# A change to a kernel

A Trainium2 kernel in raw Bass. Each change is traced through the code before it is run; then its result is given, and at the end why.

## The inputs

The reference program's inputs, by name, type and shape:

~~~text
x: float32 [8, 128, 256]
ctx_2048: float32 [8, 128, 256]
L0_ffn_Wg: float32 [704, 256]
L0_ffn_Wu: float32 [704, 256]
L0_ffn_Wd: float32 [256, 704]
L0_ffn_Wr: float32 [8, 256]
L0_ffn_Ag: float32 [8, 16, 256]
L0_ffn_Bg: float32 [8, 704, 16]
L0_ffn_Au: float32 [8, 16, 256]
L0_ffn_Bu: float32 [8, 704, 16]
L0_ffn_Ad: float32 [8, 16, 704]
L0_ffn_Bd: float32 [8, 256, 16]
~~~

## The kernel

This version passes the check below. Parts that the changes do not touch are left out, as marked.

~~~python
from contextlib import ExitStack
import concourse.bass as bass
from concourse import mybir
F32 = mybir.dt.float32
F32R = mybir.dt.float32r
I32 = mybir.dt.int32
U32 = mybir.dt.uint32
ALU = mybir.AluOpType
ACT = mybir.ActivationFunctionType
AX = mybir.AxisListType
B, R, D = 8, 128, 256
H, HD = 8, 16
SCALE = float(HD) ** -0.5
F = 704
E, RANK = 8, 16
LORA = 2.0
EPS = 1e-5
NT = B * R
KD = D // 128
MT = (F + 127) // 128
TAIL = F - (MT - 1) * 128
C = 512
NC = NT // C
TC = C // 128
ORDER = [0, 2, 4, 6, 1, 3, 5, 7]
NQ = 3
NH = 4
LAG = 3
MAXROW = 96
RSQRT_SEED = 0x5F3759DF
RSQRT_STEPS = 12
PIECES = [("wr", KD * E), ("ag", KD * 128), ("au", KD * 128), ("wg", KD * MT * 128), ("wu", KD * (MT - 1) * 128),
          ("bg", MT * 128), ("bu", MT * 128), ("wd", MT * D), ("ad", MT * 128), ("bd", D)]
AT = {}
NW = 0
# ... lines 36 to 38 left out
WPARTS = 8
WP = NW // WPARTS
STACK_Q, STACK_K = (0, 0, 1), (0, 1, 0)
def parts_to(name):
    return -(-(AT[name] + dict(PIECES)[name]) // WP)
def xattn_lora_ffn_kernel(nc, x, ctx_in, ctxT, weights, sel, out):
# ... lines 45 to 48 left out
    scratch = nc.dram_tensor("scratch", [B, 4, R, D], F32, kind="Internal").ap()
    with ExitStack() as ctx:
        def sb(name, shape, dt=F32, to=None):
            return (to or ctx).enter_context(nc.sbuf_tensor(name, shape, dt))
        def sem(name):
            return ctx.enter_context(nc.semaphore(name))
        bank = [ctx.enter_context(nc.psum_tensor(f"bank{i}", [128, 512], F32)) for i in range(8)]
        S_BANK, ST_BANK, MAX_BANK, UZ_BANK = [bank[0], bank[1], bank[7]], bank[2:4], bank[4], bank[5:7]
        GU_BANK, O_BANK, D_BANK = [bank[0:2], bank[2:4]], bank[4:6], bank[6:8]
        LOGIT_BANK = [bank[4], bank[7]]
        Z_BANK = [[bank[0], bank[1]], [bank[3], bank[3]]]
        MASK_BANK = [[bank[4], bank[7], bank[4], bank[7]], [bank[3]] * 4]
# ... lines 61 to 80 left out
        Q = sb("Q", [128, NQ, H, D], F32R, to=att)
        K = sb("K", [128, NQ, H, D], F32R, to=att)
        V = sb("V", [128, 2, 2, H, 32], to=att)
        ones = sb("ones", [128, 2, 32], to=att)
        P = sb("P", [128, H, 2, D], to=att)
# ... lines 86 to 153 left out
        w_lo_done = sem("w_lo_done")
        ln2_stat = sem("ln2_stat")
        ln2_step = sem("ln2_step")
        xn_done = sem("xn_done")
        xT_ready = sem("xT_ready")
# ... lines 159 to 188 left out
        def W(part, name, at_col, n):
            a = AT[name] + at_col
            return (w_hi, w_lo)[part][:, a:a + n]
        PASSES = [(0, 0), (1, 0), (0, 1)]
        STAGES = [(m, kind) for m0 in range(0, MT, 2) for kind in range(3) for m in (m0, m0 + 1)]
        NS = len(STAGES)
        READ, CHOSEN, SELECTED = 2, 12, 18
        def group(b):
            return min(b, 2) if b < 4 else 3
        def repeated(i):
            return sels[:, i, :, :].rearrange("p t (e a) -> p (t e) a", a=1).to_broadcast([128, TC * E, RANK])
        def wide_out(i):
            return wide[:, i, :, :, :].rearrange("p t e r -> p (t e) r")
        def pair(xT, p):
            return xT[:, :, 256 * p:256 * (p + 1)].rearrange("p k (b t) -> p b k t", b=2)
        def turned(p):
            bk = MAX_BANK if p == 0 else bank[7]
            return bk[:, :].rearrange("p (b k t) -> p b k t", b=2, k=KD)
        @block.sync
        def _(sp):
            def load(dst, src, g, done):
                b0, b1 = ((0, 1), (1, 2), (2, 4), (4, B))[g]
                sp.dma_start(dst[:, b0:b1, :], src[:, b0:b1, :]).then_inc(done[g], 16)
            def write_k(b):
                sp.wait_ge(lo_k, b + 1)
                sp.dma_start(scratch[b, 2:4].rearrange("t p m -> p t m"), split[:, b % 2, 2:4, :].bitcast(F32))\
                    .then_inc(wrote_k[b % 2], 16)
            def write_q(b):
                sp.wait_ge(lo_q, b + 1)
                sp.dma_start(scratch[b, 0:2].rearrange("t p m -> p t m"), split[:, b % 2, 0:2, :].bitcast(F32))\
                    .then_inc(wrote_q[b % 2], 16)
            def stacks(b, buf, half0, halves, wrote, loaded):
                n = b % NQ
                if b >= NQ:
                    sp.wait_ge(st_ready, H * (b - NQ + 1))
                elif b == 0:
                    sp.wait_ge(c_zero0k if buf is K else c_zero0q, 1)
                else:
                    sp.wait_ge(c_zero, 2 * b)
                sp.wait_ge(wrote[b % 2], 16 * (b // 2 + 1))
                for i, half in enumerate(halves):
                    sp.dma_start(buf[HD * i:HD * (i + 1), n, :, :].bitcast(F32),
                                 scratch[b, half0 + half].rearrange("(h d) m -> d h m", d=HD)).then_inc(loaded[n], 16)
            def stack_k(b):
                stacks(b, K, 2, STACK_K, wrote_k, k_loaded)
                if 0 < b < NQ:
                    sp.wait_ge(c_sel, 1)
                    sp.dma_start(K[MAXROW:MAXROW + 16, b, :, :].bitcast(F32), K[MAXROW:MAXROW + 16, 0, :, :].bitcast(F32))\
                        .then_inc(s_sel[b], 16)
            def stack_q(b):
                stacks(b, Q, 0, STACK_Q, wrote_q, q_loaded)
            def load_weights(w):
                if w >= 2:
                    sp.wait_ge(w_lo_done, w - 1)
                sp.dma_start(w_raw[:, w % 2, :], weights[:, w * WP:(w + 1) * WP]).then_inc(s_w[w], 16)
# ... lines 244 to 284 left out
        def _(pool):
            def zero(buf, n, done):
                pool.memset(buf[:, n, :, :].bitcast(U32), 0).then_inc(done, 1)
            def low_k(b):
                if b >= 2:
                    pool.wait_ge(wrote_k[b % 2], 16 * (b // 2))
                pool.wait_ge(hi_k, b + 1)
                pool.tensor_tensor(split[:, b % 2, 3, :], c_sb[:, b, :], split[:, b % 2, 2, :].bitcast(F32),
                                   ALU.subtract).then_inc(lo_k, 1)
            def low_q(b):
                if b >= 2:
                    pool.wait_ge(wrote_q[b % 2], 16 * (b // 2))
                pool.wait_ge(hi_q, b + 1)
                pool.tensor_tensor(split[:, b % 2, 1, :], qf[:, b % 2, :], split[:, b % 2, 0, :].bitcast(F32),
                                   ALU.subtract).then_inc(lo_q, 1)
            def values(b):
                r = b % 2
                pool.wait_ge(s_ctxT[min(b // 2, 1)], 16)
                if b == 0:
                    pool.wait_ge(c_vzero, 1)
                if b >= 2:
                    pool.wait_ge(uz_done, 2 * (b - 1))
                src = ct_sb[:, b, :, :].rearrange("p k (g t c) -> p k g t c", t=2, c=HD)
                dst = V[:, r, :, :, :].rearrange("p k (g t) c -> p k g t c", t=2)
                pool.tensor_copy(dst[:, :, :, 0, 0:16], src[:, :, :, 0, :])
                pool.tensor_copy(dst[:, :, :, 1, 16:32], src[:, :, :, 1, :]).then_inc(v_ready, 1)
            def residual(b):
                pool.wait_ge(at_done, b + 1)
                if b == 0:
                    pool.wait_ge(c_sel, 1)
                pool.tensor_tensor(x1[:, b, :], x_sb[:, b, :], at[:, b % 2, :], ALU.add).then_inc(x1_done, 1)
            def low_w(w):
                cols = slice(w * WP, (w + 1) * WP)
                pool.wait_ge(w_hi_done, w + 1)
                pool.tensor_tensor(w_lo[:, cols], w_raw[:, w % 2, :], w_hi[:, cols].bitcast(F32),
                                   ALU.subtract).then_inc(w_lo_done, 1)
            def widen(c):
                pool.wait_ge(r_step, SELECTED * c + SELECTED)
                if c >= 1:
                    pool.wait_ge(mask_ready, 4 * c)
                for i in (2, 3):
                    pool.tensor_scalar(wide_out(i), repeated(i), LORA, None, ALU.mult).then_inc(wide_rest, 1)
            zero(Q, 0, c_zero0q)
            pool.memset(ident[:, :], 0.0).then_inc(c_ident, 1)
# ... lines 329 to 367 left out
        def _(act):
            def high_k(b):
                act.wait_ge(s_ctx[group(b)], 16)
                if b >= 2:
                    act.wait_ge(wrote_k[b % 2], 16 * (b // 2))
                act.activation(split[:, b % 2, 2, :], c_sb[:, b, :], ACT.Copy).then_inc(hi_k, 1)
            def high_q(b):
                if b >= 2:
                    act.wait_ge(wrote_q[b % 2], 16 * (b // 2))
                act.wait_ge(qf_ready, b + 1)
                act.activation(split[:, b % 2, 0, :], qf[:, b % 2, :], ACT.Copy).then_inc(hi_q, 1)
            def high_w(w):
                act.wait_ge(s_w[w], 16)
                act.activation(w_hi[:, w * WP:(w + 1) * WP], w_raw[:, w % 2, :], ACT.Copy).then_inc(w_hi_done, 1)
            def max_rows(b):
                act.wait_ge(mt_ready, b + 1)
                if b >= 2:
                    act.wait_ge(rows_loaded[b % 2], 16 * (b // 2))
                act.activation(mx_rows[:, b % 2, :], MAX_BANK[0:16, 0:D], ACT.Copy).then_inc(mt_copied, 1)
                act.wait_ge(mt_copied, b + 1)
                if b >= NQ:
                    act.wait_ge(st_ready, H * (b - NQ + 1))
                act.dma_start(Q[MAXROW:MAXROW + 16, b % NQ, :, :].bitcast(F32),
                              mx_rows[:, b % 2, :].bitcast(F32).rearrange("p (a m) -> p a m", a=1).to_broadcast([16, H, D]))\
                    .then_inc(rows_loaded[b % 2], 16)
            def exp(b, i):
                n = H * b + i
                act.wait_ge(st_ready, n + 1)
                if n >= H:
                    act.wait_ge(uz_done, n // 4 - 1)
                act.activation(P[:, n % H, :, :], ST_BANK[n % 2][:, :], ACT.Exp, scale=SCALE).then_inc(exp_done, 1)
            def high_x(p):
                act.wait_ge(xT_ready, p + 1)
                act.activation(pair(xT_hi, p), turned(p), ACT.Copy).then_inc(xT_hi_done, 1)
            def copy_logits(c):
                act.wait_ge(lT_ready, c + 1)
                if c >= 1:
                    act.wait_ge(logits_ready, c)
                act.activation(lT[:, :], LOGIT_BANK[c][0:E, :], ACT.Copy).then_inc(lT_copied, 1)
            def copy_z(c, j):
                act.wait_ge(z_ready, 2 * c + j + 1)
                if c >= 1:
                    act.wait_ge(z_masked, 4 * c)
                act.activation(z_raw[:, j, :], Z_BANK[c][j][:, :], ACT.Copy).then_inc(z_copied, 1)
            def exp_logits(c):
                act.wait_ge(r_step, SELECTED * c + READ)
                if c >= 1:
                    act.wait_ge(r_step, SELECTED * c)
                act.activation(pr[:, :, :], lg[:, :, :], ACT.Exp).then_inc(r_exp, 1)
            def high_z(c, k):
                act.wait_ge(z_masked, 4 * c + k + 1)
                act.activation(z_hi[:, c, k // 2, k % 2, :], z[:, k // 2, k % 2, :], ACT.Copy).then_inc(z_hi_done, 1)
            def copy_mask(c, k):
                act.wait_ge(mask_ready, 4 * c + 2 + k + 1)
                act.activation(weight_mask[:, c, k, :], MASK_BANK[c][2 + k][:, :], ACT.Copy).then_inc(mask_copied, 1)
            def gate(n):
                m, kind = STAGES[n % NS]
                p = TAIL if m == MT - 1 else 128
                act.wait_ge(gu_ready, n + 1)
                if n >= 2:
                    act.wait_ge(hid_done, n - 1)
                act.activation(silu[0:p, n % 2, :], GU_BANK[m % 2][0][0:p, :], ACT.Silu).then_inc(silu_done, 1)
            def high_h(n):
                m, kind = STAGES[n % NS]
                p = TAIL if m == MT - 1 else 128
                act.wait_ge(hid_done, n + 1)
                if n >= NH:
                    act.wait_ge(down_done, n - NH + 1)
                act.activation(h_hi[0:p, n % NH, :], hid[0:p, n % 3, :], ACT.Copy).then_inc(h_hi_done, 1)
            def high_a(c, o):
                n = 2 * c + o
                act.wait_ge(low_sum, n + 1)
                if c >= 1:
                    act.wait_ge(o_ready, 2 * c)
                half = slice(o * C // 2, (o + 1) * C // 2)
                act.activation(a_hi[:, half], low[:, 0, half], ACT.Copy).then_inc(a_hi_done, 1)
            high_k(0)
            high_k(1)
            high_q(0)
            act.wait_ge(c_zero0k, 1)
            act.wait_ge(s_sel[0], 16)
            act.activation(K[MAXROW:MAXROW + 16, 0, :, :], sel_sb[MAXROW:MAXROW + 16, :, :], ACT.Copy).then_inc(c_sel, 1)
            high_k(2)
            high_q(1)
            high_q(2)
            high_k(3)
            max_rows(0)
            high_q(3)
            for b in range(B):
                if b == B - 1:
                    high_x(1)
                for i in range(H):
                    exp(b, i)
                    if 1 <= b < B - 1 and i == 7:
                        high_w(b - 1)
                    if b == 0 and i == 3:
                        max_rows(1)
                    if i == 5:
                        if 1 <= b < B - 1:
                            max_rows(b + 1)
                        if b + 4 < B:
                            high_k(b + 4)
                            high_q(b + 4)
                    if b == 6 and i == 1:
                        high_x(0)
                    if b == B - 1 and i == 1:
                        copy_logits(0)
                    if b == B - 1 and i == 3:
                        copy_z(0, 0)
                        high_w(b - 1)
                        exp_logits(0)
                    if b == B - 1 and i == 5:
                        copy_z(0, 1)
            high_z(0, 0)
            high_z(0, 1)
            high_w(WPARTS - 1)
            gate(0)
            copy_mask(0, 0)
            high_z(0, 2)
            high_z(0, 3)
            high_h(0)
            gate(1)
            copy_mask(0, 1)
            for n in range(2, NC * NS):
                for step in (high_h, gate) if n in (NS, NC * NS - 1) else (gate, high_h):
                    step(n - (step is high_h))
                if n in (3, 5):
                    high_x(n // 2 + 1)
                if n == 6:
                    copy_logits(1)
                if n == 8:
                    exp_logits(1)
                if n in (12, 13):
                    copy_z(1, n - 12)
                if n == 15:
                    high_z(1, 0)
                    high_z(1, 1)
                if n == 16:
                    high_z(1, 2)
                    high_z(1, 3)
                if n == 17:
                    copy_mask(1, 0)
                if n == 18:
                    copy_mask(1, 1)
                if n == NS + 1:
                    high_a(0, 0)
                    high_a(0, 1)
            high_h(NC * NS - 1)
            high_a(NC - 1, 0)
            high_a(NC - 1, 1)
        @block.tensor
        def _(pe):
            def scores(b, i):
                n, q, h = H * b + i, b % NQ, ORDER[i]
                if i == 0:
                    pe.wait_ge(k_loaded[q], 16 * len(STACK_K) * (b // NQ + 1))
                    pe.wait_ge(q_loaded[q], 16 * len(STACK_Q) * (b // NQ + 1))
                if n >= 3:
                    pe.wait_ge(max_done, n - 2)
                for mh in range(2):
                    mm = pe.matmul(S_BANK[n % 3][:, mh * D:(mh + 1) * D], Q[0:96, q, h, mh * 128:(mh + 1) * 128],
                                   K[0:96, q, h, :], start=True, stop=True)
                mm.then_inc(s_ready, 1)
            def scoresT(b, i):
                n, q, h = H * b + i, b % NQ, ORDER[i]
                if i == 0:
                    if b < NQ:
                        if b == 0:
                            pe.wait_ge(c_sel, 1)
                        else:
                            pe.wait_ge(s_sel[b], 16)
                    pe.wait_ge(rows_loaded[b % 2], 16 * (b // 2 + 1))
                if n >= 2:
                    pe.wait_ge(exp_done, n - 1)
                rows = MAXROW + 16
                for nh in range(2):
                    mm = pe.matmul(ST_BANK[n % 2][:, nh * D:(nh + 1) * D], K[0:rows, q, h, nh * 128:(nh + 1) * 128],
                                   Q[0:rows, q, h, :], start=True, stop=True)
                mm.then_inc(st_ready, 1)
            def max_rows(b):
                pe.wait_ge(mx_lo, b + 1)
                if b >= 1:
                    pe.wait_ge(mt_copied, b)
                if b == B - 1:
                    pe.wait_ge(xT_hi_done, 1)
                    pe.wait_ge(xT_lo_done, 1)
                for mh in range(2):
                    mm = pe.matmul(MAX_BANK[0:16, mh * 128:(mh + 1) * 128],
                                   mx_split[:, b % 2, mh, :, :].bitcast(F32).rearrange("p a h -> p (a h)"),
                                   ident[:, :], start=True, stop=True)
                mm.then_inc(mt_ready, 1)
            def pv(b, s, halves=(0, 1)):
                if halves[0] == 0:
                    pe.wait_ge(exp_done, H * b + 4 * (s + 1))
                uz = UZ_BANK[b % 2]
                if s == 0 and halves[0] == 0:
                    pe.wait_ge(v_ready, b + 1)
                    if b >= 2:
                        pe.wait_ge(at_done, b - 1)
                for nh in halves:
                    for p in range(4):
                        pe.matmul(uz[32 * p:32 * p + 32, 0:D], V[:, b % 2, nh, 2 * p + s, :], P[:, 4 * s + p, nh, :],
                                  start=(s == 0 and nh == 0), stop=(s == 1 and nh == 1), skip_group_check=True)
                    for p in range(4):
                        mm = pe.matmul(uz[32 * p:32 * p + 32, D:2 * D], ones[:, s, :], P[:, 4 * s + p, nh, :],
                                       start=False, stop=(s == 1 and nh == 1), skip_group_check=True)
                if halves[-1] == 1:
                    mm.then_inc(uz_done, 1)
            def turn_x(p):
                pe.wait_ge(xn_done, 2 * p + 2)
                if p == 0:
                    pe.wait_ge(mt_copied, B - 1)
                if p == 1:
                    pe.wait_ge(max_done, H * B)
                if p == 2:
                    pe.wait_ge(mask_copied, 2)
                if p == 3:
                    pe.wait_ge(xT_hi_done, p)
                    pe.wait_ge(xT_lo_done, p)
                for b in (2 * p, 2 * p + 1):
                    for k in range(KD):
                        mm = pe.transpose(turned(p)[:, b % 2, k, :], xn2[:, b % 4, k * 128:(k + 1) * 128], ident[:, :])
                mm.then_inc(xT_ready, 1)
            pe.wait_ge(c_ident, 2)
            pe.wait_ge(c_ones, 2)
            xT = (xT_hi, xT_lo)
            def logits(c):
                pe.wait_ge(xT_hi_done, 2 * c + 2)
                pe.wait_ge(xT_lo_done, 2 * c + 2)
                if c == 0:
                    pe.wait_ge(w_lo_done, parts_to("wr"))
                    pe.wait_ge(mt_copied, B)
                for i, (wp, xp) in enumerate(PASSES):
                    for k in range(KD):
                        mm = pe.matmul(LOGIT_BANK[c][0:E, :], W(wp, "wr", k * E, E), xT[xp][:, k, c * C:(c + 1) * C],
                                       start=(i == 0 and k == 0), stop=(i == 2 and k == KD - 1))
                mm.then_inc(lT_ready, 1)
            def turn_logits(c):
                pe.wait_ge(lT_copied, c + 1)
                for t in range(TC):
                    mm = pe.matmul(LOGIT_BANK[c][:, t * E:(t + 1) * E], lT[:, t * 128:(t + 1) * 128], ident[0:E, 0:E],
                                   start=True, stop=True)
                mm.then_inc(logits_ready, 1)
            def z_rows(c, j):
                if c == 0:
                    pe.wait_ge(w_lo_done, parts_to("au"))
                    pe.wait_ge(max_done, H * B)
                elif j == 0:
                    pe.wait_ge(hid_done, 12)
                else:
                    pe.wait_ge(z_copied, 2 * c + 1)
                for i, (wp, xp) in enumerate(PASSES):
                    for k in range(KD):
                        mm = pe.matmul(Z_BANK[c][j][:, :], W(wp, ("ag", "au")[j], k * 128, 128),
                                       xT[xp][:, k, c * C:(c + 1) * C], start=(i == 0 and k == 0),
                                       stop=(i == 2 and k == KD - 1))
                mm.then_inc(z_ready, 1)
            def masks(c, i):
                if c == 0:
                    if i == 0:
                        pe.wait_ge(r_step, READ)
                    if i >= 2:
                        pe.wait_ge(z_masked, 2 * (i - 1))
                else:
                    if i == 0:
                        pe.wait_ge(z_copied, 2 * c + 2)
                    if i in (1, 2):
                        pe.wait_ge(z_masked, 4 * c + 2 * i)
                    if i == 3:
                        pe.wait_ge(mask_copied, 2 * c + 1)
                if i < 2:
                    pe.wait_ge(wide_first, 2 * c + i + 1)
                else:
                    pe.wait_ge(wide_rest, 2 * c + i - 1)
                for t in range(TC):
                    mm = pe.transpose(MASK_BANK[c][i][:, t * 128:(t + 1) * 128],
                                      wide[:, i, t, :, :].rearrange("p e r -> p (e r)"), ident[:, :])
                mm.then_inc(mask_ready, 1)
            def stage(c, i):
                m, kind = STAGES[i]
                n = NS * c + i
                g, u = GU_BANK[m % 2]
                if n < 2:
                    if n == 0:
                        pe.wait_ge(z_copied, 2)
                        pe.wait_ge(w_lo_done, parts_to("wu"))
                    else:
                        pe.wait_ge(exp_done, H * B)
                else:
                    pe.wait_ge(hid_done, n - 1)
                if c >= 1 and i == 1:
                    pe.wait_ge(mask_copied, 2 * c + 2)
                if n == 2:
                    pe.wait_ge(w_lo_done, parts_to("bu"))
                if i == 2:
                    pe.wait_ge(z_hi_done, 4 * c + 2)
                    pe.wait_ge(z_lo_done, 4 * c + 2)
                if i == 4:
                    pe.wait_ge(z_hi_done, 4 * c + 4)
                    pe.wait_ge(z_lo_done, 4 * c + 4)
                tail = m == MT - 1
                if kind == 0:
                    for wp, xp in PASSES:
                        for k in range(KD):
                            rhs = xT[xp][:, k, c * C:(c + 1) * C]
                            first = (wp, xp, k) == (0, 0, 0)
                            mm = pe.matmul(g[:, :], W(wp, "wg", (k * MT + m) * 128, 128), rhs,
                                           start=first, stop=False, skip_group_check=True)
                            if not tail:
                                mm = pe.matmul(u[:, :], W(wp, "wu", (k * (MT - 1) + m) * 128, 128), rhs,
                                               start=first, stop=False, skip_group_check=True)
                else:
                    for j, (name, to) in enumerate((("bg", g), ("bu", g if tail else u))):
                        for wp, zp in PASSES:
                            mm = pe.matmul(to[:, :], W(wp, name, m * 128, 128), (z_hi, z_lo)[zp][:, c, kind - 1, j, :],
                                           start=False, stop=(kind == 2), skip_group_check=True)
                mm.then_inc(gu_ready, 1)
            def down(c, i):
                m, kind = STAGES[i]
                n = NS * c + i
                s = n % NH
                pe.wait_ge(h_hi_done, n + 1)
                pe.wait_ge(h_lo_done, n + 1)
                if i == 0:
                    if c == 0:
                        pe.wait_ge(mask_copied, 1)
                        pe.wait_ge(at_done, B)
                        pe.wait_ge(w_lo_done, WPARTS)
                    else:
                        pe.wait_ge(y_done, 2 * c)
                if c == 0 and (m, kind) == (0, 2):
                    pe.wait_ge(r_step, SELECTED + READ)
                if c >= 1 and m == 0 and kind > 0:
                    pe.wait_ge(low_done, 3 * (c - 1) + (1, 3)[kind - 1])
                passes = [(0, h_hi), (1, h_hi)] if m == MT - 1 else [(0, h_hi), (1, h_hi), (0, h_lo)]
                for j, (wp, h) in enumerate(passes):
                    if kind == 0:
                        for t in range(TC):
                            mm = pe.matmul(O_BANK[t // 2][:, (t % 2) * D:(t % 2 + 1) * D],
                                           h[:, s, t * 128:(t + 1) * 128], W(wp, "wd", m * D, D),
                                           start=(m == 0 and j == 0 and t % 2 == 0), stop=False, skip_group_check=True)
                    else:
                        mm = pe.matmul(D_BANK[kind - 1][:, :], W(wp, "ad", m * 128, 128), h[:, s, :],
                                       start=(m == 0 and j == 0), stop=(m == MT - 1 and j == len(passes) - 1))
                mm.then_inc(down_done, 1)
            def lora_out(c, o):
                pe.wait_ge(a_hi_done, 2 * c + o + 1)
                for wp, a in ((0, a_hi), (1, a_hi), (0, a_lo)):
                    if a is a_lo:
                        pe.wait_ge(a_lo_done, 2 * c + o + 1)
                    for t in (2 * o, 2 * o + 1):
                        mm = pe.matmul(O_BANK[o][:, (t % 2) * D:(t % 2 + 1) * D], a[:, t * 128:(t + 1) * 128],
                                       W(wp, "bd", 0, D), start=False, stop=True, skip_group_check=True)
                mm.then_inc(o_ready, 1)
            for i in range(H):
                scores(0, i)
            max_rows(0)
            for i in range(H):
                scores(1, i)
            for i in range(H):
                if i == 5:
                    pv(0, 0, (0,))
                scoresT(0, i)
                if i == 3:
                    max_rows(1)
                if i >= 5:
                    scores(2, i - 5)
            scores(2, 3)
            pv(0, 0, (1,))
            for b in range(1, B - 1):
                scoresT(b, 0)
                scores(b + 1, 4)
                scoresT(b, 1)
                scores(b + 1, 5)
                pv(b - 1, 1, (0,))
                if b == 6:
                    turn_x(0)
                scoresT(b, 2)
                scores(b + 1, 6)
                scoresT(b, 3)
                scores(b + 1, 7)
                pv(b - 1, 1, (1,))
                scoresT(b, 4)
                scoresT(b, 5)
                max_rows(b + 1)
                pv(b, 0, (0,))
                for i in (6, 7):
                    scoresT(b, i)
                    if b + 2 < B:
                        scores(b + 2, i - 6)
                if b + 2 < B:
                    scores(b + 2, 2)
                pv(b, 0, (1,))
                if b + 2 < B:
                    scores(b + 2, 3)
            b = B - 1
            turn_x(1)
            for i in range(H):
                scoresT(b, i)
                if i == 1:
                    pv(b - 1, 1)
                    logits(0)
                if i == 2:
                    turn_logits(0)
                if i == 3:
                    z_rows(0, 0)
                if i == 5:
                    z_rows(0, 1)
                    pv(b, 0, (0,))
                    masks(0, 0)
                    masks(0, 1)
                    pv(b, 0, (1,))
            pv(b, 1)
            for i in range(NS):
                stage(0, i)
                if i == 0:
                    masks(0, 2)
                if i == 1:
                    masks(0, 3)
                if i in (3, 5):
                    turn_x(i // 2 + 1)
                if i == 6:
                    logits(1)
                if i == 7:
                    turn_logits(1)
                if i in (12, 13):
                    z_rows(1, i - 12)
                if i == 14:
                    masks(1, 0)
                if i == 17:
                    masks(1, 2)
                if i >= LAG:
                    down(0, i - LAG)
                if i == 15:
                    masks(1, 1)
            for i in range(NS):
                stage(1, i)
                if i == 0:
                    masks(1, 3)
                    for j in range(NS - LAG, NS):
                        down(0, j)
                if i == 3:
                    lora_out(0, 0)
                    lora_out(0, 1)
                if i == 4:
                    down(1, 0)
                if i >= 4:
                    down(1, i - LAG)
            for i in range(NS - LAG, NS):
                down(1, i)
            lora_out(1, 0)
            lora_out(1, 1)
        @block.vector
        def _(dve):
            def low_x(p):
                dve.wait_ge(xT_hi_done, p + 1)
                dve.tensor_tensor(pair(xT_lo, p), turned(p), pair(xT_hi, p).bitcast(F32), ALU.subtract)\
                    .then_inc(xT_lo_done, 1)
            def rsqrt_steps(which, b0, b1, done, before):
                cols = slice(b0, b1)
                v, t, y = nr_v[:, cols], nr_t[:, cols], rstd[:, which, cols]
                steps = [lambda: dve.tensor_scalar(v, mv[:, which, cols, 1], EPS, None, ALU.add),
                         lambda: dve.tensor_scalar(y.bitcast(U32), v.bitcast(U32), 1, None, ALU.logical_shift_right),
                         lambda: dve.tensor_scalar(y.bitcast(I32), y.bitcast(I32), -1, RSQRT_SEED, ALU.mult, ALU.add)]
                for _ in range(3):
                    steps += [lambda: dve.scalar_tensor_tensor(out=t, in0=y, scalar=-0.5, in1=y, op0=ALU.mult, op1=ALU.mult),
                              lambda: dve.tensor_tensor(t, t, v, ALU.mult),
                              lambda: dve.scalar_tensor_tensor(out=y, in0=t, scalar=1.5, in1=y, op0=ALU.add, op1=ALU.mult)]
                assert len(steps) == RSQRT_STEPS
                for n, step in enumerate(steps):
                    if n:
                        dve.wait_ge(done, before + n)
                    step().then_inc(done, 1)
                    yield
                dve.wait_ge(done, before + RSQRT_STEPS)
                yield
            def go_on(steps, n):
                for _ in range(n):
                    next(steps, None)
            def rsqrt(which, b0, b1, done, before):
                for _ in rsqrt_steps(which, b0, b1, done, before):
                    pass
                return before + RSQRT_STEPS
            def normalise(b):
                if b >= 4:
                    dve.wait_ge(xT_ready, (b - 4) // 2 + 1)
                dve.tensor_scalar(xn2[:, b % 4, :], x1[:, b, :], mv[:, 1, b, 0:1], rstd[:, 1, b:b + 1],
                                  ALU.subtract, ALU.mult).then_inc(xn_done, 1)
            def ln1_stats(b):
                dve.wait_ge(s_x[group(b)], 16)
                dve.bn_stats(stats[:, 0, b, :], x_sb[:, b, :]).then_inc(ln_stat, 1)
                dve.wait_ge(ln_stat, 2 * b + 1)
                dve.bn_aggr(mv[:, 0, b, :], stats[:, 0, b, :]).then_inc(ln_stat, 1)
            def q_full(b):
                if b >= 2:
                    dve.wait_ge(lo_q, b - 1)
                dve.tensor_scalar(qf[:, b % 2, :], x_sb[:, b, :], mv[:, 0, b, 0:1], rstd[:, 0, b:b + 1],
                                  ALU.subtract, ALU.mult).then_inc(qf_ready, 1)
            def maxima(b, i):
                n = H * b + i
                dve.wait_ge(s_ready, n + 1)
                if i == 0 and b >= 2:
                    dve.wait_ge(mx_lo, b - 1)
                dve.tensor_reduce(mx[:, b % 2, :, ORDER[i]], S_BANK[n % 3][:, :].rearrange("p (a n) -> p a n", a=2),
                                  AX.X, ALU.max).then_inc(max_done, 1)
            def max_split(b):
                r = b % 2
                dve.wait_ge(max_done, H * (b + 1))
                if b >= 2:
                    dve.wait_ge(mt_ready, b - 1)
                dve.tensor_copy(mx_split[:, r, :, 0, :], mx[:, r, :, :]).then_inc(mx_hi, 1)
                dve.wait_ge(mx_hi, b + 1)
                dve.tensor_tensor(mx_split[:, r, :, 1, :], mx[:, r, :, :], mx_split[:, r, :, 0, :].bitcast(F32),
                                  ALU.subtract).then_inc(mx_lo, 1)
            def norm(b):
                dve.wait_ge(uz_done, 2 * (b + 1))
                dve.reciprocal(rz[:, :], UZ_BANK[b % 2][:, D:2 * D]).then_inc(rz_done, 1)
                dve.wait_ge(rz_done, b + 1)
                if b >= 2:
                    dve.wait_ge(x1_done, b - 1)
                dve.tensor_tensor(at[:, b % 2, :], UZ_BANK[b % 2][:, 0:D], rz[:, :], ALU.mult).then_inc(at_done, 1)
            def ln2_stats(b):
                dve.wait_ge(x1_done, b + 1)
                dve.bn_stats(stats[:, 1, b, :], x1[:, b, :]).then_inc(ln2_stat, 1)
                dve.wait_ge(ln2_stat, 2 * b + 1)
                dve.bn_aggr(mv[:, 1, b, :], stats[:, 1, b, :]).then_inc(ln2_stat, 1)
            step = [0]
            def done(ins, beside=None):
                step[0] += 1
                ins.then_inc(r_step, 1)
                if beside is not None:
                    go_on(beside, 1)
                dve.wait_ge(r_step, step[0])
            def col(i):
                return mcol[:, i, :].rearrange("p (t a) -> p t a", a=1).to_broadcast([128, TC, E])
            def choose(c, beside=None):
                dve.wait_ge(logits_ready, c + 1)
                if c == 0:
                    dve.wait_ge(c_rev, 1)
                else:
                    dve.wait_ge(wide_rest, 2 * c)
                    dve.wait_ge(r_exp, c)
                lgt = LOGIT_BANK[c][:, 0:TC * E].rearrange("p (t e) -> p t e", e=E)
                done(dve.tensor_reduce(mcol[:, 0, :], lgt, AX.X, ALU.max), beside)
                done(dve.tensor_tensor(lg[:, :, :], lgt, col(0), ALU.subtract), beside)
                assert step[0] == SELECTED * c + READ
                done(dve.scalar_tensor_tensor(out=tmp[:, :, :], in0=lg[:, :, :], scalar=0.0, in1=rev[:, :, :],
                                              op0=ALU.is_ge, op1=ALU.mult), beside)
                done(dve.tensor_reduce(mcol[:, 1, :], tmp[:, :, :], AX.X, ALU.max), beside)
                done(dve.tensor_tensor(sels[:, 0, :, :], rev[:, :, :], col(1), ALU.is_equal), beside)
                done(dve.scalar_tensor_tensor(out=lg2[:, :, :], in0=sels[:, 0, :, :], scalar=-3e38, in1=lg[:, :, :],
                                              op0=ALU.mult, op1=ALU.add), beside)
                done(dve.tensor_reduce(mcol[:, 2, :], lg2[:, :, :], AX.X, ALU.max), beside)
                done(dve.tensor_tensor(tmp[:, :, :], lg2[:, :, :], col(2), ALU.is_ge), beside)
                done(dve.tensor_tensor(tmp[:, :, :], tmp[:, :, :], rev[:, :, :], ALU.mult), beside)
                done(dve.tensor_reduce(mcol[:, 3, :], tmp[:, :, :], AX.X, ALU.max), beside)
                done(dve.tensor_tensor(second[:, :, :], rev[:, :, :], col(3), ALU.is_equal), beside)
                done(dve.tensor_tensor(sels[:, 1, :, :], second[:, :, :], sels[:, 0, :, :], ALU.subtract), beside)
                assert step[0] == SELECTED * c + CHOSEN
                if c >= 1:
                    dve.wait_ge(mask_ready, 4 * c)
                for i in range(2):
                    dve.tensor_scalar(wide_out(i), repeated(i), LORA, None, ALU.mult).then_inc(wide_first, 1)
            def weigh(c):
                dve.wait_ge(r_exp, c + 1)
                done(dve.tensor_reduce(mcol[:, 4, :], pr[:, :, :], AX.X, ALU.add))
                done(dve.reciprocal(mcol[:, 5, :], mcol[:, 4, :]))
                done(dve.tensor_tensor(pr[:, :, :], pr[:, :, :], col(5), ALU.mult))
                done(dve.tensor_tensor(sels[:, 2, :, :], pr[:, :, :], sels[:, 0, :, :], ALU.mult))
                done(dve.tensor_tensor(sels[:, 3, :, :], pr[:, :, :], second[:, :, :], ALU.mult))
                done(dve.tensor_copy(mcol[:, 0, :], mcol[:, 5, :]))
                assert step[0] == SELECTED * (c + 1)
            def mask_z(c, d):
                dve.wait_ge(mask_ready, 4 * c + d + 1)
                dve.wait_ge(z_copied, 2 * c + 2)
                if c >= 1:
                    dve.wait_ge(z_hi_done, 4 * c)
                    dve.wait_ge(z_lo_done, 4 * c)
                for j in range(2):
                    dve.tensor_tensor(z[:, d, j, :], z_raw[:, j, :], MASK_BANK[c][d][:, :], ALU.mult).then_inc(z_masked, 1)
            def low_z(c, d):
                for j in range(2):
                    dve.wait_ge(z_hi_done, 4 * c + 2 * d + j + 1)
                    dve.tensor_tensor(z_lo[:, c, d, j, :], z[:, d, j, :], z_hi[:, c, d, j, :].bitcast(F32),
                                      ALU.subtract).then_inc(z_lo_done, 1)
            def gate(n):
                m, kind = STAGES[n % NS]
                tail = m == MT - 1
                p = TAIL if tail else 128
                dve.wait_ge(silu_done, n + 1)
                if n >= 3:
                    dve.wait_ge(h_hi_done, n - 2)
                    dve.wait_ge(h_lo_done, n - 2)
                up = GU_BANK[m % 2][0][64:128, :] if tail else GU_BANK[m % 2][1][:, :]
                dve.tensor_tensor(hid[0:p, n % 3, :], silu[0:p, n % 2, :], up, ALU.mult).then_inc(hid_done, 1)
            def low_h(n):
                m, kind = STAGES[n % NS]
                tail = m == MT - 1
                p = TAIL if tail else 128
                dve.wait_ge(h_hi_done, n + 1)
                dve.wait_ge(hid_done, n + 1)
                to = h_hi[64:128, n % NH, :] if tail else h_lo[:, n % NH, :]
                dve.tensor_tensor(to, hid[0:p, n % 3, :], h_hi[0:p, n % NH, :].bitcast(F32),
                                  ALU.subtract).then_inc(h_lo_done, 1)
            def down_rows0(c):
                dve.wait_ge(down_done, NS * c + NS - 2)
                dve.wait_ge(mask_copied, 2 * c + 2)
                if c >= 1:
                    dve.wait_ge(a_hi_done, 2 * c)
                dve.tensor_tensor(low[:, 0, :], D_BANK[0][:, :], weight_mask[:, c, 0, :], ALU.mult).then_inc(low_done, 1)
            def down_rows1(c, o):
                dve.wait_ge(down_done, NS * (c + 1))
                half = slice(o * C // 2, (o + 1) * C // 2)
                dve.tensor_tensor(low[:, 1, half], D_BANK[1][:, half], weight_mask[:, c, 1, half], ALU.mult)\
                    .then_inc(low_done, 1)
                dve.wait_ge(low_done, 3 * c + o + 2)
                dve.tensor_tensor(low[:, 0, half], low[:, 0, half], low[:, 1, half], ALU.add).then_inc(low_sum, 1)
            def low_a(c, o):
                half = slice(o * C // 2, (o + 1) * C // 2)
                dve.wait_ge(a_hi_done, 2 * c + o + 1)
                if c >= 1:
                    dve.wait_ge(o_ready, 2 * c)
                dve.tensor_tensor(a_lo[:, half], low[:, 0, half], a_hi[:, half].bitcast(F32), ALU.subtract)\
                    .then_inc(a_lo_done, 1)
            def final(c, o):
                dve.wait_ge(o_ready, 2 * c + o + 1)
                if c >= 1:
                    dve.wait_ge(s_out[o], 16 * c)
                b = TC * c + 2 * o
                dve.tensor_tensor(y_sb[:, o, :], x1[:, b:b + 2, :].rearrange("p b d -> p (b d)"), O_BANK[o][:, :],
                                  ALU.add).then_inc(y_done, 1)
            dve.memset(K[:, 0, :, :].bitcast(U32), 0).then_inc(c_zero0k, 1)
            ln1_stats(0)
            dve.wait_ge(ln_stat, 2)
            at_step = rsqrt(0, 0, 1, ln_step, 0)
            q_full(0)
            for b in range(1, 4):
                ln1_stats(b)
            dve.wait_ge(ln_stat, 8)
            at_step = rsqrt(0, 1, 4, ln_step, at_step)
            q_full(1)
            q_full(2)
            for i in range(H):
                maxima(0, i)
            max_split(0)
            q_full(3)
            for i in range(H):
                maxima(1, i)
            max_split(1)
            for b in range(4, B):
                ln1_stats(b)
            dve.wait_ge(ln_stat, 2 * B)
            rsqrt(0, 4, B, ln_step, at_step)
            q_full(4)
            q_full(5)
            for i in range(3):
                maxima(2, i)
            for b in range(1, B - 1):
                if b == 5:
                    dve.wait_ge(ln2_stat, 8)
                ln2 = rsqrt_steps(1, 0, 4, ln2_step, 0) if b == 5 else iter(())
                for i in range(3, H):
                    maxima(b + 1, i)
                    go_on(ln2, 1)
                    if b == 6 and i == 5:
                        low_x(0)
                max_split(b + 1)
                go_on(ln2, 1)
                norm(b - 1)
                if b == 6:
                    normalise(2)
                    normalise(3)
                go_on(ln2, 1)
                if b + 2 < B:
                    for i in range(3):
                        maxima(b + 2, i)
                        go_on(ln2, 1)
                ln2_stats(b - 1)
                if b + 5 < B:
                    q_full(b + 5)
                if b == 5:
                    go_on(ln2, RSQRT_STEPS)
                    normalise(0)
                    normalise(1)
            low_x(1)
            norm(B - 2)
            ln2_stats(B - 2)
            dve.wait_ge(ln2_stat, 2 * (B - 1))
            ln2 = rsqrt_steps(1, 4, B - 1, ln2_step, RSQRT_STEPS)
            choose(0, ln2)
            go_on(ln2, 1)
            weigh(0)
            for b in range(4, B - 1):
                normalise(b)
            mask_z(0, 0)
            mask_z(0, 1)
            norm(B - 1)
            low_z(0, 0)
            gate(0)
            low_z(0, 1)
            low_h(0)
            gate(1)
            ln2_stats(B - 1)
            dve.wait_ge(ln2_stat, 2 * B)
            rsqrt(1, B - 1, B, ln2_step, 2 * RSQRT_STEPS)
            normalise(B - 1)
            for n in range(2, NC * NS):
                if n in (NS, NC * NS - 1):
                    low_h(n - 1)
                gate(n)
                if n == NS + 3:
                    final(0, 0)
                    final(0, 1)
                if n in (14, 15):
                    mask_z(1, n - 14)
                if n not in (NS, NC * NS - 1):
                    low_h(n - 1)
                if n in (3, 5):
                    low_x(n // 2 + 1)
                if n == 7:
                    choose(1)
                if n == 9:
                    weigh(1)
                if n == NS:
                    down_rows0(0)
                if n in (16, 18):
                    low_z(1, n // 2 - 8)
                if n == NS:
                    down_rows1(0, 0)
                    down_rows1(0, 1)
                if n == NS + 1:
                    low_a(0, 0)
                    low_a(0, 1)
            down_rows0(NC - 1)
            low_h(NC * NS - 1)
            for o in range(2):
                down_rows1(NC - 1, o)
            for o in range(2):
                low_a(NC - 1, o)
            for o in range(2):
                final(NC - 1, o)
_OUTS = [((8, 128, 256), "float32")]
def kernel(**inputs):
    import numpy as _np
    import concourse.bacc as _bacc
    from concourse import mybir as _mybir
    from concourse.bass_utils import run_bass_kernel_spmd as _run
    a = {k: _np.ascontiguousarray(v) for k, v in inputs.items()}
    ctx_in = a["ctx_2048"]
    def tiles(m, width):
        k = m.shape[0] // 128
        o = _np.zeros((128, k, width), m.dtype)
        o[:, :, :m.shape[1]] = m.reshape(k, 128, m.shape[1]).transpose(1, 0, 2)
        return o.reshape(128, k * width)
    full, tail = (MT - 1) * 128, TAIL
    wg, wu = a["L0_ffn_Wg"].T, a["L0_ffn_Wu"].T
    wg_l = _np.concatenate([wg, wu[:, full:]], axis=1)
    wu_l = wu[:, :full]
    ag = a["L0_ffn_Ag"].reshape(E * RANK, D).T
    au = a["L0_ffn_Au"].reshape(E * RANK, D).T
    bg = a["L0_ffn_Bg"].transpose(0, 2, 1).reshape(E * RANK, F)
    bu = a["L0_ffn_Bu"].transpose(0, 2, 1).reshape(E * RANK, F)
    pad = _np.zeros((E * RANK, tail), bg.dtype)
    bg_l = _np.concatenate([bg, pad], axis=1)
    bu_l = _np.concatenate([bu[:, :full], pad, bu[:, full:]], axis=1)
    def twice_tail(m):
        return tiles(_np.concatenate([m, m[full:]], axis=0), m.shape[1])
    wd_l = twice_tail(a["L0_ffn_Wd"].T)
    ad_l = twice_tail(a["L0_ffn_Ad"].reshape(E * RANK, F).T)
    bd_l = a["L0_ffn_Bd"].transpose(0, 2, 1).reshape(E * RANK, D)
    parts = {"wg": tiles(wg_l, MT * 128), "wu": tiles(wu_l, (MT - 1) * 128), "ag": tiles(ag, 128), "au": tiles(au, 128),
             "wr": tiles(a["L0_ffn_Wr"].T, E), "bg": bg_l, "bu": bu_l, "wd": wd_l, "ad": ad_l, "bd": bd_l}
    weights = _np.concatenate([parts[name] for name, _ in PIECES], axis=1)
    sel = _np.zeros((2, H, H, D), _np.float32)
    for h in range(H):
        sel[:, h, h, :] = -1.0
    arrays = {
        "x": a["x"], "ctx_in": ctx_in, "ctxT": _np.ascontiguousarray(ctx_in.transpose(0, 2, 1)),
        "weights": _np.ascontiguousarray(weights), "sel": sel.reshape(2 * H, H, D),
    }
    nc = _bacc.Bacc("TRN2", target_bir_lowering=False, num_devices=1)
    args = [nc.dram_tensor(n, v.shape, _mybir.dt.from_np(v.dtype), kind="ExternalInput").ap() for n, v in arrays.items()]
    for i, (shape, dtype) in enumerate(_OUTS):
        args.append(nc.dram_tensor(f"out_{i}", shape, _mybir.dt.from_np(_np.dtype(dtype)), kind="ExternalOutput").ap())
    xattn_lora_ffn_kernel(nc, *args)
    r = _run(nc, [arrays], core_ids=[0])
    return r.results[0]["out_0"]
~~~

## The check

Each version is built for the chip and then run in the instruction-level simulator with its race detector on. The run must end, and the outputs must be finite and agree with the reference within bounds. A version can fail by a data race, a semaphore race, a deadlock, NaN or inf, wrong values, a read of memory that it has not written, or a refusal by the build. The simulator fills memory that was never written with NaN and refuses most reads of bytes that still belong to an earlier tile.

## Change 1, to the kernel above

~~~diff
--- before.py
+++ after.py
@@ -491,11 +491,11 @@
             for n in range(2, NC * NS):
                 for step in (high_h, gate) if n in (NS, NC * NS - 1) else (gate, high_h):
                     step(n - (step is high_h))
-                if n in (3, 5):
-                    high_x(n // 2 + 1)
-                if n == 6:
+                if n in (3, 6):
+                    high_x(n // 3 + 1)
+                if n == 7:
                     copy_logits(1)
-                if n == 8:
+                if n == 9:
                     exp_logits(1)
                 if n in (12, 13):
                     copy_z(1, n - 12)
@@ -767,16 +767,16 @@
                 if i == 1:
                     pv(b - 1, 1)
                     logits(0)
-                if i == 2:
+                if i == 3:
                     turn_logits(0)
-                if i == 3:
                     z_rows(0, 0)
                 if i == 5:
                     z_rows(0, 1)
+                if i == 6:
                     pv(b, 0, (0,))
-                    masks(0, 0)
-                    masks(0, 1)
-                    pv(b, 0, (1,))
+            masks(0, 0)
+            masks(0, 1)
+            pv(b, 0, (1,))
             pv(b, 1)
             for i in range(NS):
                 stage(0, i)
@@ -784,11 +784,11 @@
                     masks(0, 2)
                 if i == 1:
                     masks(0, 3)
-                if i in (3, 5):
-                    turn_x(i // 2 + 1)
-                if i == 6:
+                if i in (3, 6):
+                    turn_x(i // 3 + 1)
+                if i == 7:
                     logits(1)
-                if i == 7:
+                if i == 8:
                     turn_logits(1)
                 if i in (12, 13):
                     z_rows(1, i - 12)
@@ -1067,10 +1067,6 @@
             low_z(0, 1)
             low_h(0)
             gate(1)
-            ln2_stats(B - 1)
-            dve.wait_ge(ln2_stat, 2 * B)
-            rsqrt(1, B - 1, B, ln2_step, 2 * RSQRT_STEPS)
-            normalise(B - 1)
             for n in range(2, NC * NS):
                 if n in (NS, NC * NS - 1):
                     low_h(n - 1)
@@ -1082,11 +1078,16 @@
                     mask_z(1, n - 14)
                 if n not in (NS, NC * NS - 1):
                     low_h(n - 1)
-                if n in (3, 5):
-                    low_x(n // 2 + 1)
-                if n == 7:
+                if n == 4:
+                    ln2_stats(B - 1)
+                    dve.wait_ge(ln2_stat, 2 * B)
+                    rsqrt(1, B - 1, B, ln2_step, 2 * RSQRT_STEPS)
+                    normalise(B - 1)
+                if n in (3, 6):
+                    low_x(n // 3 + 1)
+                if n == 8:
                     choose(1)
-                if n == 9:
+                if n == 10:
                     weigh(1)
                 if n == NS:
                     down_rows0(0)
~~~

### Trace

**Step 1, the diff.**
- ACT loop: `high_x(3)` moves from n=5 to n=6, `copy_logits(1)` from 6 to 7, `exp_logits(1)` from 8 to 9. Touches bank7, `xT_ready`, `lT_ready`, `r_step`.
- PE, batch 7: `turn_logits(0)` moves from i=2 to i=3, before `z_rows(0, 0)`. `pv(b, 0, (0,))` moves to i=6. `masks(0, 0)`, `masks(0, 1)` and `pv(b, 0, (1,))` move behind the score loop. Touches banks 0, 4, 6, 7.
- PE, stage loop of chunk 0: `turn_x(3)` from i=5 to 6, `logits(1)` from 6 to 7, `turn_logits(1)` from 7 to 8. Touches bank7, `xT_ready`, `lT_ready`, `logits_ready`.
- DVE: the block `ln2_stats(B - 1)` to `normalise(B - 1)` leaves its place after `gate(1)`.
- DVE loop: that block returns at n=4. `low_x(3)` goes from 5 to 6, `choose(1)` from 7 to 8, `weigh(1)` from 9 to 10.

**Step 2, index arithmetic.** `n // 3 + 1` gives 2 at n=3 and 3 at n=6. ACT, PE and DVE all use the same pair, so each of `turn_x`, `high_x` and `low_x` still runs once for p=2 and p=3.

**Step 3, batch 7 on PE against ACT.** The new PE order is scoresT 0, 1, `pv(6,1)`, `logits(0)`, scoresT 2, 3, `turn_logits(0)`, `z_rows(0,0)`, scoresT 4, 5, `z_rows(0,1)`, scoresT 6, `pv(7,0,(0,))`, scoresT 7, masks, pv.

Can ACT stall against it? After exp 1 ACT runs `copy_logits(0)`, which waits `lT_ready` 1, set before scoresT 2. After exp 3 come `copy_z(0, 0)` on `z_ready` 1 and `exp_logits(0)` on `r_step` 2; both producers sit before scoresT 4 on PE. scoresT 4 (n=60) waits `exp_done` 59, that is exp 2 of batch 7. `copy_z(0, 1)` after exp 5 needs `z_ready` 2, issued before scoresT 6. scoresT 6 waits `exp_done` 61, met by exp 4. The exps at n=60 to 63 wait `uz_done` 14, met by `pv(6,1)`. No cycle here.

**Step 4, banks in the moved masks.** MASK_BANK[0][0] is bank4, which also holds LOGIT_BANK[0]. `masks(0, 0)` waits `r_step` READ=2, reached only after both DVE reads of the logits. MASK_BANK[0][1] is bank7, last holding `turned(1)`; `logits(0)` on PE already waited `xT_hi_done` 2 and `xT_lo_done` 2, so both readers have finished. The split pv accumulates in bank6, which masks do not touch, and `pv(7,0,(0,))` waits `exp_done` 60 and `at_done` 6. DVE reaches `mask_z(0, 0)` before `norm(7)`; PE issues masks before `pv(b, 0, (1,))`, and masks need only `wide_first` from `choose(0)`. Closed.

**Step 5, the moved LN block.** Does `turn_x(2)` at i=3 lose its input? It waits `xn_done` 6; the normalises of batches 0 to 6 supply 7 before `mask_z(0, 0)`. `turn_x(3)` at i=6 waits `xn_done` 8, met by `normalise(7)` at DVE n=4. That one writes slot 3 after `xT_ready` 2, so `turn_x(1)` has read the slot. The third `rsqrt` starts at 24, which the two earlier runs of 12 steps supply. To reach n=4, DVE needs `gate(4)` and `low_h(3)`, whose stages PE issues by i=4. `low_x(2)` at n=3 needs `high_x(2)`, which needs `turn_x(2)` at PE i=3, and that waits `mask_copied` 2, made by ACT before its loop. No stall up to i=6.

**Step 6, the stage loop at i=6 to 8.** MT = (704+127)//128 = 6, so NS = 18. `STAGES` begins (0,0), (1,0), (0,1), (1,1), (0,2), (1,2). Therefore entry 4 has m=0, kind=2.

At each trip PE runs `stage(0, i)`, then the special calls, then `if i >= LAG: down(0, i - LAG)` with LAG=3. At i=6 that is `down(0, 3)`, (1,1), in bank6. At i=7 it is `down(0, 4)`, (0,2), in D_BANK[1], which is bank7.

`down` has `if c == 0 and (m, kind) == (0, 2): pe.wait_ge(r_step, SELECTED + READ)`, a wait for 20. The question is who raises `r_step` to 20. The only printed increment is `ins.then_inc(r_step, 1)` in the DVE's `done`. `choose(0)` makes 12 and `weigh(0)` 6, giving 18. The 19th and 20th are the first two operations of `choose(1)`, which begins with `dve.wait_ge(logits_ready, c + 1)`, that is 2.

`logits_ready` is raised by `turn_logits`: once for chunk 0, and the second time in `turn_logits(1)`. The changed PE code issues that at i=8:
- i=7: `stage(0, 7)`, `logits(1)`, `down(0, 4)` waiting for `r_step` 20.
- i=8: `stage(0, 8)`, `turn_logits(1)`.

The wait at i=7 stands ahead of `turn_logits(1)` in the PE's own stream. Before the change `turn_logits(1)` was at i=7, ahead of `down(0, 4)` in the same trip.

**Step 7, can anything get past it?** The Trainium skill's architecture page states that each engine has its own instruction stream and program counter and meets the others through semaphores. The tensor engine page allows only LDWEIGHTS to be pulled ahead, with matmuls in program order, so the matmuls of `turn_logits(1)` cannot overtake `down(0, 4)`. The cycle is PE on `r_step` 20, DVE's `choose(1)` on `logits_ready` 2, and `logits_ready` 2 on the blocked PE. ACT's `copy_logits(1)` at n=7 can complete after `logits(1)`, yet it raises only `lT_copied`.

Does DVE get as far as `choose(1)`? It hardly matters: wherever DVE stops earlier, `r_step` stays at 18. The cycle holds on every schedule.

**Step 8, the remaining places.** `exp_logits(1)` at n=9 and `weigh(1)` at n=10 lie beyond the block. `turn_x(3)` in bank7 waits `xT_hi_done` 3 and `xT_lo_done` 3, and `logits(1)` in bank7 waits both at 4, so the bank is ordered until then. No new operand or allocation appears. Some of SP and Pool is left out, but no unseen line there is needed for the PE order.

**Step 9, weighing.** Steps 3 to 5 turned up no race or uninitialised read before PE trip i=7. The late `turn_logits(1)` is certain to leave PE waiting for `r_step` 20 for ever, with DVE and then ACT stopping behind it. The forecast is a deadlock.

Verdict before the run: it deadlocks (chance of passing: 2 in 100).

### Result

The version deadlocked.

~~~text
DeadlockException: Deadlock detected!
simulate(): machine quiescent with 39 timeline(s) still parked — deadlock:
  core 0 I-1854: parked on SemWait { wait: SyncWait { sync_type: semaphore, id: 172, ant_name: Some("r_step"), wait_mode: sem_ge_imm, wait_value: Some(20), wait_reg: None }, receive_overhead_ns: 29 }
  core 0 I-195: parked on SemWait { wait: SyncWait { sync_type: semaphore, id: 194, ant_name: Some("y_done"), wait_mode: sem_ge_imm, wait_value: Some(1), wait_reg: None }, receive_overhead_ns: 0 }
  core 0 I-2972: parked on SemWait { wait: SyncWait { sync_type: semaphore, id: 184, ant_name: Some("silu_done"), wait_mode: sem_ge_imm, wait_value: Some(9), wait_reg: None }, receive_overhead_ns: 11 }
  core 0 I-341: parked on SemWait { wait: SyncWait { sync_type: semaphore, id: 172, ant_name: Some("r_st
~~~

## Trying a fix

Step 6 found the `r_step` 20 wait, `down(0, 4)` at PE i=7. The `silu_done` 9 wait is DVE's `gate(8)`, needing `stage(0, 8)` behind that PE wait, so `choose(1)` at n=8 is also too late. Both `turn_logits(1)` and `choose(1)` must return to trip 7. The message is cut.

~~~diff
--- before.py
+++ after.py
@@ -789,5 +789,5 @@
                 if i == 7:
                     logits(1)
-                if i == 8:
+                if i == 7:
                     turn_logits(1)
                 if i in (12, 13):
@@ -1086,5 +1086,5 @@
                 if n in (3, 6):
                     low_x(n // 3 + 1)
-                if n == 8:
+                if n == 7:
                     choose(1)
                 if n == 10:
~~~

PE trip 7 now issues `stage(0, 7)`, `logits(1)` and `turn_logits(1)` before `down(0, 4)`. ACT's `copy_logits(1)` at n=7 and DVE's `choose(1)` at n=7 need only stages up to 7, so `r_step` reaches 20. `exp_logits(1)` at n=9 still precedes `weigh(1)` at n=10, and `gate(9)` comes before either. Bank7 keeps its waits. The remaining risk is a fault in the moved batch 7 calls or in left-out Pool and SP lines, which the deadlock hid. Chance of passing: 90 in 100.

The patched version passed the check.

The run confirms that trip 7 now completes, and the check found no later fault; the patched version was not run on a chip. The patch cures the fault. It gives up the one-trip delay of `turn_logits(1)` and `choose(1)` and keeps the change's other moves, such as `turn_x(3)` at i=6 and `weigh(1)` at n=10. The two hunks were run only together, so neither is proven alone.

## Why change 1 failed

The deciding rule comes from the code and the Trainium skill's pages on the architecture and on TensorE: each engine runs its own stream, so a wait whose producer stands behind it there, directly or through another engine, is never met. Matmuls keep program order, so a chip would hang too. Before the change, `turn_logits(1)` at i=7 and `choose(1)` at n=7 protected these lines.

The trace in hindsight. The forecast was right. Step 6 decided it: the wait for 20 precedes `turn_logits(1)`, and `r_step` stands at 18.

Step 7's "DVE's `choose(1)` on `logits_ready` 2" is a real dependency but not the wait at which DVE stops: DVE is parked in `gate(8)`, ahead of `choose(1)` at n=8. The step left DVE's reach open and missed that this move alone closes a cycle (not run separately).

Step 9's "with DVE and then ACT stopping behind it" has the order reversed: DVE waits on ACT's `gate(8)`.

Step 3's "both producers sit before scoresT 4 on PE" is false for `r_step`, which DVE raises.

Step 4's "need only `wide_first`" is loose but harmless: `masks(0, 0)` also waits for `r_step` READ, as the step itself says, and `choose(0)` raises that before `wide_first`.

The park at trip 8 shows that execution got past the moved batch-7 and LN code, and the patched version, which keeps those moves, passed.

To carry over. When software-pipelined calls are shifted by a trip, list each wait of that trip, those inside lagged calls such as `down(0, i - LAG)` included, and check that no producer, on any engine, stands behind that wait or behind work that needs what the waiting engine issues after it.
